# A change to a kernel

A Trainium2 kernel in raw Bass. Each change is traced through the code before it is run; then its result is given, and at the end why.

## The inputs

From the reference program:

~~~python
kernel_name = 'mk_conv_preact_d2_conv_nchw768_r2_ae757d'
~~~

The reference program's inputs, by name, type and shape:

~~~text
x: float32 [8, 384, 32, 32]
L0_conv_w_qkv: float32 [1152, 384]
L0_conv_w_proj: float32 [384, 384]
L0_conv_b_proj: float32 [384]
L1_conv_proj_w: float32 [384, 384, 3, 3]
L1_conv_proj_b: float32 [384]
L1_conv_off_w: float32 [18, 384, 3, 3]
L1_conv_off_b: float32 [18]
L1_conv_mask_w: float32 [9, 384, 3, 3]
L1_conv_mask_b: float32 [9]
L1_conv_gamma: float32 [384]
L1_conv_beta: float32 [384]
~~~

## The kernel

This version passes the check below. Parts that the changes do not touch are left out, as marked.

~~~python
import concourse.bass as bass
from concourse import mybir
from contextlib import ExitStack
import numpy as np
BATCH, CH, HW, PIX = 8, 384, 32, 1024
PART = 128
CT = CH // PART
HEADS, HD = 8, 48
PAIRS = HEADS // 2
HEAD_B = 64
PAIR_ROWS = HEAD_B + HD
QK_COLS = PAIR_ROWS + 1
# ... lines 13 to 20 left out
GRID_ROWS = list(range(POS_CH, LO_ROW)) + list(range(LO_ROW + POS_CH, LO_ROW + POS_CH + POS_CH + 1 - (LO_ROW - POS_CH)))
CONV_TILES = PART // LO_ROW
HALF = 512
QT = PIX // PART
TILE_ROWS = HW // QT
# ... lines 26 to 30 left out
P_BUFS, LAG = 4, 3
PAD = HW + 2
STEPS = HEADS * QT
UNITS = 2 * TAPS
# ... lines 35 to 49 left out
def row_windows(u, reach):
    half, _, ky = unit(u)
# ... lines 52 to 55 left out
def made(u, reach):
    out = []
    for g in range(BOX_X):
        x0, x1 = column_window(u, g, reach)
        rows = row_windows(u, reach)
        if reach == NEAR_OFF:
            first, second, third = rows
            groups = [[first, third], [second]]
# ... lines 64 to 69 left out
        for group in groups:
            segs, o = [], 0
            for r, lo, hi in group:
                segs.append((r, lo, hi, o))
                o += (hi - lo) * (x1 - x0)
            out.append((g, x0, x1, segs, o))
# ... lines 76 to 83 left out
    return divmod(u * per_unit(reach) + c + ring(reach), per_unit(reach))
GROUPS_AT, SHIFT_AT = 18, 20
STATS_AT = {4 + 2 * n: n for n in range(2 * CT)}
NORM_AT = {24: 0, 32: 1, 40: 2}
TRANSPOSE_AT = {38: ("oT", 0, 0), 39: ("oT", 0, 1), 54: ("oT", 1, 0), 55: ("oT", 1, 1), 61: ("oT", 2, 0)}
BIAS_AT = {12: (0,), 13: (1,), 14: (2,)}
Y_AT, Y_STATS_AT = TAPS + 1, TAPS + 2
READERS = {"v": "AD", "qk": "AD", "max": "D", "maxT": "A", "gn": "D", "oT": "AD", "proj": "D", "comb": "AD",
           "pos": "A", "mask": "D", "reach": "D", "hx": "A", "hy": "D"}
QK = [("qk", i, w, h) for i in range(PAIRS) for w in range(2) for h in range(2)]
MAXIMA = [("max", i, n) for i in range(PAIRS) for n in range(4 * QT)]
DRAIN = QK[0:LAG + 1]
GN_FILL = QK[LAG + 1:LAG + 3]
V_BANKS = (2, 0, 1, 3, 4, 5, 3, 4)
V_PRODUCTS = 3 * CT
def slot_fills():
    samples, convs, maxima, made = [[] for _ in range(UNITS)], [[] for _ in range(UNITS)], list(MAXIMA), list(QK[LAG + 3:])
    convs[0] = made[:2]
    made = made[2:]
    due = []
    for u in range(1, UNITS):
        samples[u], maxima = maxima[:4], maxima[4:]
        convs[u], due = due, []
        convs[u] += made[:2]
        made = made[2:]
        count = 2 if u < 5 else 4
        convs[u] += maxima[:count]
        maxima = maxima[count:]
        due = [("maxT", n[1]) for n in samples[u] + convs[u] if n[0] == "max" and n[2] == 4 * QT - 1]
    if maxima or made or due != [("maxT", PAIRS - 1)]:
        raise ValueError("all chunks must have a slot")
    return samples, convs
SAMPLE_FILL, CONV_FILL = slot_fills()
LAST_MAX = [u for i in range(2) for u in range(UNITS) if MAXIMA[(i + 1) * 4 * QT - 1] in SAMPLE_FILL[u] + CONV_FILL[u]]
ALONE_AT = {1: 1, LAST_MAX[0]: 2, LAST_MAX[1]: 3}
def beside(u, start):
    fills = CONV_FILL[u] if start else []
    if u + 2 >= UNITS:
        return fills
# ... lines 123 to 147 stand in the diff
    out += [("comb",), ("pos", 0), ("reach",), ("mask", 0), ("pos", 1), ("mask", 1)]
    return with_readers(out)
def tap_chunks(reach, start):
    out = [(("hx", 0, g), "A", 1) for g in range(BOX_X)]
    out += [(("hy", 0, c), "D", weight(reach)) for c in range(ring(reach))]
    for u in range(UNITS):
        for c in range(per_unit(reach)):
            if start and c < len(SAMPLE_FILL[u]):
                out += with_readers([SAMPLE_FILL[u][c]])
            nu, nc = ahead(u, c, reach)
            if nu < UNITS:
                if nc < BOX_X:
                    out.append((("hx", nu, nc), "A", 1))
                out.append((("hy", nu, nc), "D", weight(reach)))
        out += with_readers(beside(u, start))
    if start:
# ... lines 164 to 172 stand in the diff
class Section:
    def __init__(self, chunks, before, batch=0, banks=2):
        self.banks = banks
        self.chunks, self.follows, self.start = chunks, bool(before), len(before)
        self.index = {n: g for g, (n, _, _) in enumerate(chunks)}
        self.base = {w: batch * reads(PER_BATCH, w) + reads(before, w) for w in "FAD"}
    def at(self, name, who):
        return self.base[who] + reads(self.chunks[:self.index[name] + 1], who)
    def bank(self, name):
        return (self.start + self.index[name]) % self.banks
    def replaced(self, name):
        g = self.index[name] - self.banks
        if g >= 0:
            return [(w, self.base[w] + reads(self.chunks[:g + 1], w)) for w in self.chunks[g][1]]
# ... lines 187 to 202 stand in the diff
PER_P = UNITS * CT
PER_HATS, PER_SPLIT_HATS = UNITS, UNITS - 1
BOTH = HEAD_B + LO_ROW + TAPS
def build(nc, x, wqk, wv, wp, wd, wc, bias_p, bias_c, bias_d, gamma, beta, c16, grid, c32, out, x1_d, y_d):
    fp32, fp16, bf16 = mybir.dt.float32, mybir.dt.float16, mybir.dt.bfloat16
    ALU, ACT, AX = mybir.AluOpType, mybir.ActivationFunctionType, mybir.AxisListType
    ctx = ExitStack()
    with ctx:
        def sb(name, shape, dt):
            return ctx.enter_context(nc.sbuf_tensor(name, shape, dt))
        def sem(name):
            return ctx.enter_context(nc.semaphore(name))
        X1 = sb("X1", [128, CT, PIX], fp32)
        XA = sb("XA", [128, CT, 2, PIX], fp16)
        XB = sb("XB", [128, 2, CT, PIX], fp16)
        XP = sb("XP", [128, 2, CT, PAD, PAD], fp16)
        QK4 = sb("QK4", [128, 4, PAIRS, PIX], fp16)
        QH, QL, KH, KL = [QK4[:, n, :, :] for n in range(4)]
        QZ = sb("QZ", [128, 2, 2, PIX], fp16)
        VS = sb("VS", [128, QT, HEADS, VCOL + 1], fp16)
        P32 = sb("P32", [128, P_BUFS, PIX], fp32)
        PL = sb("PL", [128, P_BUFS, PIX], fp16)
        TAPW = CT * CH
        WALL = sb("WALL", [128, (2 * TAPS + 2) * TAPW], fp16)
        WQK = sb("WQK", [128, 2, CT, 2 * PAIRS, QK_COLS], fp16)
        WP = sb("WP", [128, 2, CT, CH], fp16)
        WC = sb("WC", [128, CT * TAPS, 2 * OFF_CH], fp16)
        SEL = sb("SEL", [128, 2 * TAPS + BOX_Y + BOX_X + 1, 128], fp16)
        C32 = sb("C32", [128, 128 + 128 + HEAD_B + 4], fp32)
        BIAS = sb("BIAS", [128, 4, CT], fp32)
        CBIAS = sb("CBIAS", [128, 2], fp32)
        MXP = sb("MXP", [128, 2, 2 * QT, 2], fp32)
        MX = sb("MX", [128, 2 * QT], fp32)
        MR = sb("MR", [2 * QT, 128], fp16)
        ORS = sb("ORS", [128, QT], fp32)
        ST6 = sb("ST6", [128, 6, 6], fp32)
        MV = sb("MV", [128, 2], fp32)
        GM = sb("GM", [128, 8], fp32)
        BST = sb("BST", [128, CT, 2 * BATCH, 6], fp32)
# ... lines 242 to 258 left out
        ON = XP[:, :, :, :, :].rearrange("p a t h w -> p (a t h w)")[:, 0:2 * CT * PIX].bitcast(fp32) \
            .rearrange("p (q c) -> p q c", q=QT)
# ... lines 261 to 275 left out
        O = [R6[:, 4 + n, 0:QT * (HD + 1)].rearrange("p (q d) -> p q d", q=QT) for n in range(2)]
# ... lines 277 to 306 left out
        p_low_dve = sem("p_low_dve")
        p_low_pool = sem("p_low_pool")
# ... lines 309 to 349 left out
        for t in range(CT):
            n = 2 * PAIRS * 2 * HD
            dst = [[WQK[:, hl, t, :, half * HEAD_B:half * HEAD_B + HD] for hl in range(2)] for half in range(2)]
            pieces.append((wqk[:, t * n:(t + 1) * n], n, dst))
        pieces.append((wv, TAPW, [[WALL[:, WVO + hl * TAPW:WVO + (hl + 1) * TAPW] for hl in range(2)]]))
        pieces.append((wp, TAPW, [[WP[:, hl, :, :].rearrange("p t n -> p (t n)") for hl in range(2)]]))
        pieces.append((wc, CT * TAPS * OFF_CH, [[WC[:, :, hl * OFF_CH:(hl + 1) * OFF_CH] for hl in range(2)]]))
        START_PIECES = CT + 1
        for n in range(TAPS):
            pieces.append((wd[:, n * TAPW:(n + 1) * TAPW], TAPW,
# ... lines 360 to 374 left out
        FINAL = [BATCH - 1] + list(range(BATCH - 1))
# ... lines 376 to 383 left out
        START_NAMES = [n for n, _, _ in START]
# ... lines 385 to 398 left out
            return {NEAR_OFF: near, MAX_OFF: far}
        def by_reach(eng, far, taps):
            with eng.If(far < 1):
                taps(NEAR_OFF)
            with eng.Else():
                taps(MAX_OFF)
        block = ctx.enter_context(nc.Block())
        @block.sync
        def _(sp):
            def load_x(b):
                sp.dma_start(X1F, x[bass.ds(b, 1), :, :].rearrange("a p n -> (a p) n")).then_inc(x_in, 16)
            def load_next(b):
                sp.dma_start(XR.rearrange("p t n -> p (t n)"),
                             x[bass.ds(b, 1), :, :].rearrange("a p n -> (a p) n")).then_inc(xa_in, 16)
            def maxima_row(i):
                for hd in range(2):
                    sp.dma_start(QH[hd * HEAD_B + MAX_ROW:hd * HEAD_B + MAX_ROW + 1, i, :],
                                 MR[hd * QT:(hd + 1) * QT, :]).then_inc(maxrow_in, 16)
            def load_piece(n):
                if n >= 3:
                    sp.wait_ge(w_low, n - 2)
                sp.dma_start(stage[n % 3][:, 0:pieces[n][1]], pieces[n][0]).then_inc(stage_in[n % 3], 16)
            for n in range(3):
                load_piece(n)
            load_next(0)
            sp.dma_start(C32[:, :], c32).then_inc(consts_in, 16)
            load_piece(3)
            sp.dma_start(SELF, c16).then_inc(consts_in, 16)
            for n, a in enumerate((bias_p, bias_d, gamma, beta)):
                sp.dma_start(BIAS[:, n, :], a).then_inc(consts_in, 16)
            sp.wait_ge(cleared, 1)
            for r in (0, HEAD_B):
                sp.dma_start(CBIAS[r:r + POS_CH, 0:1], bias_c[0:POS_CH, :]).then_inc(consts_in, 16)
                sp.dma_start(CBIAS[r + LO_ROW:r + LO_ROW + TAPS, 0:1], bias_c[POS_CH:OFF_CH, :]).then_inc(consts_in, 16)
            n = LO_ROW - POS_CH
            sp.dma_start(POSS[POS_CH:LO_ROW, :], grid[0:n, :]).then_inc(consts_in, 16)
            sp.dma_start(POSS[GRID_ROWS[n]:GRID_ROWS[-1] + 1, :], grid[n:POS_CH + 1, :]).then_inc(consts_in, 16)
            load_x(0)
            for n in range(START_PIECES, NP):
# ... lines 438 to 445 stand in the diff
                        sp.wait_ge(act_read, sec.at(QK[-1], "A"))
                        load_next(b)
            def batch(b, more):
                x1_done(b, False)
                sp.dma_start(x1_d[bass.ds(b, 1), :, :].rearrange("a p n -> (a p) n"), X1F).then_inc(x1_out, 16)
                sp.wait_ge(xn_ready, b * 3 + 3)
                sp.wait_ge(xph_ready, b * 3 + 3)
# ... lines 453 to 459 stand in the diff
            batch(BATCH - 2, False)
            x1_done(BATCH - 1, True)
            for k in range(1, min(XS, BATCH)):
                sp.dma_start(XF(k), x1_d[FINAL[k], :, :]).then_inc(xf_in[k % XS], 16)
            sp.wait_ge(y_stats, BATCH)
            if BATCH > 1:
                sp.wait_ge(y_out, BATCH * 16)
            for k in range(1, BATCH):
                if k >= 4:
                    sp.wait_ge(out_done[k % 4], 16 * (k // 4))
                sp.dma_start(YF(k), y_d[FINAL[k], :, :]).then_inc(yf_in[k % 4], 16)
                if k >= XS:
                    sp.wait_ge(added, k - XS + 1)
                    sp.dma_start(XF(k), x1_d[FINAL[k], :, :]).then_inc(xf_in[k % XS], 16)
        @block.gpsimd
        def _(pool):
            XPV = XP[:, :, :, :, :].rearrange("p a t h w -> p (a t) h w")
            def group_rstd(count):
                pool.wait_ge(gn_var, count)
                pool.tensor_tensor(GM[:, 4:5], GM[:, 3:4], MHALF, ALU.pow).then_inc(gn_rstd, 1)
            wqk_cols = WQK[:, :, :, :, :].rearrange("p a t m n -> p (a t m) n")
            pool.memset(wqk_cols[:, :, HD:HEAD_B], 0.0)
            pool.memset(wqk_cols[:, :, PAIR_ROWS:QK_COLS], 0.0)
            pool.memset(POSS[:, :], 0.0)
            pool.memset(QZ[:, :, :, :], 0.0)
            pool.memset(CBIAS[:, :], 0.0)
            pool.memset(RMX[:, :], 0.0)
            pool.memset(VS[:, :, :, 2 * HD:2 * HD + 1], 1.0).then_inc(cleared, 1)
            pool.memset(FMX[:, :], 0.0).then_inc(y_out, 16)
# ... lines 489 to 495 stand in the diff
                    if not final and s == GROUPS_AT + 1:
                        group_rstd(b * 2 + 2)
                pool.wait_ge(chunk_full, before_taps(b, final).at(("oT", CT - 1, 1), "F"))
                zeros = SEL[:, ZERO, 0:PAD].unsqueeze(1).to_broadcast([128, 2 * CT, PAD])
                pool.tensor_tensor(XPV[:, :, 0, :], zeros, zeros, ALU.add)
                pool.memset(XPV[:, :, PAD - 1, :], 0.0)
                for e in (0, PAD - 1):
                    last = pool.memset(XPV[:, :, 1:HW + 1, e], 0.0)
                last.then_inc(border_zero, 1)
                group_rstd(b * 2 + (2 if final else 3))
                def hat_halves(u, split_0, read_count):
                    v, low = TV[:, cols_of(u % 2)], H16
                    pool.wait_ge(dve_read, read_count)
                    pool.tensor_tensor(low, v, IS_LO.to_broadcast([128, HALF]), ALU.mult).then_inc(hats_scaled, 1)
                    pool.wait_ge(hats_scaled, split_0 + u)
                    pool.tensor_tensor(HL[:, u % 2, :], v, low, ALU.subtract).then_inc(hl_ready, 1)
                pool.wait_ge(reach_known, b + 1)
                pool.tensor_tensor(FMX[:, 1:2], FMX[:, 0:1], FMX[:, 0:1], ALU.add)
                far = pool.value_load(FAR[0:1, 0:1])
                secs = tap_sections(pool, b, final)
                m_0 = pool.snap(b * PER_M)
                split_0 = pool.snap(b * PER_SPLIT_HATS)
                mask_1 = pool.snap(before_taps(b, final).at(("mask", 1), "D"))
                def taps(reach):
                    sec = secs[reach]
                    def split_m(u, c):
                        o, cols = slot(u, c, reach), made(u, reach)[c][4]
                        pool.wait_ge(m_high, m_0 + (u * per_unit(reach) + c + 1) * weight(reach))
                        pool.tensor_tensor(MHL[:, 1, o:o + cols], M32[:, o:o + cols], MHL[:, 0, o:o + cols],
                                           ALU.subtract).then_inc(m_low, weight(reach))
                    hat_halves(1, split_0, mask_1)
                    for c in range(ring(reach)):
                        split_m(0, c)
                    for u in range(UNITS):
                        for c in range(per_unit(reach)):
                            nu, nc = ahead(u, c, reach)
                            if nu < UNITS:
                                split_m(nu, nc)
# ... lines 534 to 550 left out
        def _(act):
# ... lines 552 to 568 left out
            def read_chunk(name, sec, b):
# ... lines 570 to 573 left out
                if name[0] == "qk":
                    _, i, w, h = name
# ... lines 576 to 585 left out
                if name[0] == "maxT":
                    ps = chunk(sec, name)
                    if not (isinstance(b, int) and b == 0 and name[1] == 0):
                        act.wait_ge(maxrow_in, b * 32 * PAIRS + 32 * name[1])
                    act.activation(MR[:, :], ps[0:2 * QT, 0:128], ACT.Copy,
                                   scale=-1.0 / MAX_UNIT).then_inc(act_read, 1)
            def heads_alone(sec, i, b):
                if ("max", i - 2, 4 * QT - 1) in sec.index:
                    act.wait_ge(chunk_full, sec.at(("max", i - 2, 4 * QT - 1), "F"))
                if ("qk", i, 0, 1) in sec.index:
                    act.wait_ge(act_read, sec.at(("qk", i, 0, 1), "A"))
                for hd in range(2):
                    rows = slice(hd * HEAD_B, hd * HEAD_B + HD)
                    act.activation(QZ[rows, i % 2, hd, :], QH[rows, i, :], ACT.Copy).then_inc(q_alone, 1)
            act.wait_ge(cleared, 1)
            for n in range(START_PIECES):
                split_piece(n)
            act.wait_ge(consts_in, 16 * 12)
            act.wait_ge(half_bias, 1)
            act.wait_ge(gn_shift, 1)
            for t in range(CT):
                next_halves(t, 0)
            act.wait_ge(x_in, 16)
            for t in range(CT):
                bias_residual(t)
            sec, n = start_section(), START_PIECES
            for name in START_NAMES:
                read_chunk(name, sec, 0)
                if name[0] == "qk" and name[1] < 2 and name[2:] == (1, 1):
                    heads_alone(sec, name[1], 0)
                if name[0] == "maxT" and name[1] + 2 < PAIRS:
                    heads_alone(sec, name[1] + 2, 0)
                if name[0] in ("v", "qk") and n < NP:
                    split_piece(n)
                    n += 1
            def y_out_of_psum(b, half):
                act.wait_ge(y_full, b * 2 + half + 1)
                for t in (0, 2):
                    act.activation(YS[:, t, cols_of(half)], R6[:, CT + t, :], ACT.Identity,
                                   bias=BIAS[:, 1, t:t + 1], scale=W_UN).then_inc(y_act, 1)
            def after_taps(b):
                read_chunk(("maxT", PAIRS - 1), tap_section(b, NEAR_OFF), b + 1)
                act.wait_ge(y_act, b * 4 + 4)
                act.wait_ge(y_dve, b * 2 + 2)
                act.dma_start(y_d[bass.ds(b, 1), :, :].rearrange("a p n -> (a p) n"), YSF).then_inc(y_out, 16)
            def batch(b, first, final):
                sec = before_taps(b, final)
                if not first:
                    y_out_of_psum(b - 1, 1)
                for s in range(STEPS):
                    act.wait_ge(scores_full, b * STEPS + s + 1)
                    if s >= P_BUFS:
                        act.wait_ge(pv_done, b * STEPS + s - P_BUFS + 1)
# ... lines 639 to 646 stand in the diff
                        next_halves(NORM_AT[s], b + 1)
                if not final:
                    for name in DRAIN:
                        read_chunk(name, sec, b + 1)
                read_chunk(("oT", CT - 1, 1), sec, b)
                if not final:
                    heads_alone(sec, 0, b + 1)
                if not final:
                    read_chunk(GN_FILL[0], sec, b + 1)
                act.wait_ge(gn_shift, b * 2 + (2 if final else 3))
                for t in range(CT):
                    act.activation(in_boxes(XN[:, t, :]),
                                   X1[:, t, :].rearrange("p (y g x) -> p g y x", g=BOX_X, x=BOX_C), ACT.Identity,
                                   bias=GM[:, 5:6], scale=GM[:, 4:5]).then_inc(xn_ready, 1)
                    if t == 0 and not final:
                        read_chunk(GN_FILL[1], sec, b + 1)
                for t in range(CT):
                    act.wait_ge(xt_full, b * CT + t + 1)
                    for k in range(2):
                        act.activation(XT[:, 0, 4 * k:4 * k + 4, t * 128:(t + 1) * 128],
                                       R6[:, t % 2 * 2 + k, :].rearrange("p (j c) -> p j c", j=4),
                                       ACT.Copy).then_inc(xt_high, 1)
                for h in range(2):
                    act.wait_ge(conv_full, b * 2 + h + 1)
                    act.activation(CV[:, cols_of(h)], R6[:, 4 + h, :], ACT.Copy).then_inc(conv_read, 1)
                act.wait_ge(dve_read, sec.at(("comb",), "D"))
                act.activation(MSK, chunk(sec, ("comb",))[0:BOTH, :], ACT.Tanh, bias=CBIAS[0:BOTH, 1:2],
                               scale=0.5).then_inc(act_read, 1)
                act.wait_ge(act_read, sec.at(("comb",), "A"))
                def mask_high(h):
                    r = h * HEAD_B + LO_ROW
                    act.activation(POSS[MASK_ROW:MASK_ROW + TAPS, cols_of(h)], MSK[r:r + TAPS, :],
                                   ACT.Copy).then_inc(mask_high_done, 1)
                def v_halves(n):
                    act.wait_ge(v_full, b * QT + n + 1)
                    act.activation(VS[:, n, :, HD:2 * HD],
                                   R6[:, V_BANKS[n], 0:CH].rearrange("p (h d) -> p h d", d=HD),
                                   ACT.Copy, scale=W_UN).then_inc(v_high, 1)
                mask_high(0)
# ... lines 686 to 704 left out
                def taps(reach):
# ... lines 706 to 726 left out
                    for u in range(UNITS):
# ... lines 728 to 752 left out
                        if not final and u in ALONE_AT:
                            heads_alone(sec, ALONE_AT[u], b + 1)
# ... lines 755 to 773 left out
        def _(dve):
# ... lines 775 to 781 left out
            def expect(name, count):
                if chained[1] != count:
# ... lines 784 to 807 left out
            def group_shift(count):
                dve.wait_ge(gn_rstd, count)
# ... lines 810 to 814 left out
            def read_chunk(name, sec, b):
# ... lines 816 to 823 left out
                if name[0] == "qk":
                    _, i, w, h = name
# ... lines 826 to 830 left out
                if name[0] == "oT":
                    _, t, h = name
# ... lines 833 to 836 left out
                if name[0] == "max":
                    n = name[2]
                    dve.reduce_max(MXP[:, name[1] % 2, n // 2, n % 2:n % 2 + 1], chunk(sec, name)[:, :], AX.X).then_inc(dve_read, 1)
                    if n == 4 * QT - 1:
                        dve.wait_ge(dve_read, sec.at(name, "D"))
                        dve.reduce_max(MX[:, :], MXP[:, name[1] % 2, :, :], AX.X).then_inc(max_ready, 1)
            dve.wait_ge(cleared, 1)
            for n in range(START_PIECES):
                split_piece(n)
            dve.wait_ge(consts_in, 16 * 12)
            dve.tensor_scalar_mul(CBIAS[:, 1:2], CBIAS[:, 0:1], 0.5).then_inc(half_bias, 1)
            chain_from(0)
            dve.wait_ge(xa_in, 16)
            for n in range(6):
                last = half_stats(n, XR)
            partition_stats(last)
            sec, n = start_section(), START_PIECES
            read_chunk(("gn", 0), sec, 0)
            group_shift(1)
            for t in range(CT):
                next_lower(t, 0)
            for name in START_NAMES[1:]:
                read_chunk(name, sec, 0)
                if name[0] in ("v", "qk") and n < NP:
                    split_piece(n)
                    n += 1
            expect("START_LINKS", START_LINKS)
            def y_out_of_psum(b, half):
                dve.wait_ge(y_full, b * 2 + half + 1)
                dve.tensor_scalar(YS[:, 1, cols_of(half)], R6[:, CT + 1, :], W_UN, BIAS[:, 1, 1:2],
                                  ALU.mult, ALU.add).then_inc(y_dve, 1)
            def y_half_stats(b, half):
                dve.wait_ge(y_act, b * 4 + 2 * half + 2)
                dve.wait_ge(y_dve, b * 2 + half + 1)
                for t in range(CT):
                    last = dve.bn_stats(BST[:, t, bass.ds(b * 2 + half, 1), :].rearrange("p a s -> p (a s)"),
                                        YS[:, t, cols_of(half)])
                return last
            def after_taps(b):
                y_out_of_psum(b, 1)
                y_half_stats(b, 1).then_inc(y_stats, 1)
            def batch(b, first, final):
                if not first:
                    after_taps(b - 1)
                chain_from(b * BATCH_LINKS + START_LINKS)
# ... lines 882 to 888 stand in the diff
                    if not final:
                        if s in STATS_AT:
                            if STATS_AT[s] == 0:
                                dve.wait_ge(xa_in, b * 16 + 32)
                            last = half_stats(STATS_AT[s], XR)
                            if STATS_AT[s] == 5:
                                partition_stats(last)
                        if s == SHIFT_AT:
# ... lines 897 to 903 stand in the diff
                    if s >= LAG and (s - LAG) % QT == QT - 1:
                        block = (s - LAG) // QT
                        i, h = divmod(block, 2)
                        dve.wait_ge(pv_done, b * STEPS + s - LAG + 1)
                        if block == 0:
                            dve.wait_ge(y_out, b * 16 + 16)
                        link(dve.reciprocal(ORS[:, :], O[block % 2][:, :, HD]))
                        for hd in range(2):
                            head, rows = 2 * i + hd, slice(hd * 4, hd * 4 + 4)
                            last = dve.tensor_tensor(ON[:, 4 * h:4 * h + 4, head * HD:(head + 1) * HD],
                                                     O[block % 2][:, rows, 0:HD],
                                                     ORS[:, rows].unsqueeze(2).to_broadcast([128, 4, HD]), ALU.mult)
                        last.then_inc(o_norm, 1)
                if not final:
                    for name in DRAIN[LAG:]:
                        read_chunk(name, sec, b + 1)
                read_chunk(("oT", CT - 1, 1), sec, b)
                dve.wait_ge(x_biased, b * 3 + 3)
                for n in range(6):
                    t, h = divmod(n, 2)
                    dve.scalar_tensor_tensor(X1[:, t, cols_of(h)], chunk(sec, ("proj", t, h))[:, :], W_UN,
                                             X1[:, t, cols_of(h)], ALU.mult, ALU.add).then_inc(dve_read, 1)
                    dve.wait_ge(dve_read, sec.at(("proj", t, h), "D"))
                    last = half_stats(n, X1)
                partition_stats(last)
                if not final:
                    read_chunk(GN_FILL[0], sec, b + 1)
                group_var(("gn", 1), sec)
                group_shift(b * 2 + (2 if final else 3))
                dve.wait_ge(border_zero, b + 1)
                dve.wait_ge(gn_shift, b * 2 + (2 if final else 3))
                for t in range(CT):
                    dve.tensor_scalar(XP[:, 0, t, 1:HW + 1, 1:HW + 1], X1[:, t, :].rearrange("p (y x) -> p y x", x=HW),
                                      GM[:, 4:5], GM[:, 5:6], ALU.mult, ALU.add).then_inc(xph_ready, 1)
                if not final:
                    read_chunk(GN_FILL[1], sec, b + 1)
                def transposed_lower(t):
                    for k in range(2):
                        dve.wait_ge(xt_high, b * 2 * CT + 2 * t + k + 1)
# ... lines 943 to 972 left out
                def v_lower(n):
                    dve.wait_ge(v_high, b * QT + n + 1)
# ... lines 975 to 1005 left out
                def taps(reach):
                    sec = secs[reach]
                    def products_of_hats(u, c):
                        g, x0, x1, segs, _ = made(u, reach)[c]
# ... lines 1010 to 1014 left out
                        for _, lo, hi, at in segs:
# ... lines 1016 to 1075 left out
        def _(pe):
            def bank(sec, name):
                for w, count in sec.replaced(name):
                    pe.wait_ge(count_of[w], count)
# ... lines 1080 to 1084 left out
            def group_mean(name, sec, count):
                pe.wait_ge(gn_stats, count)
                pe.matmul(bank(sec, name)[:, 0:2], GMAT, MV[:, :], start=True, stop=True).then_inc(chunk_full, 1)
            def fill_chunk(name, sec, b):
# ... lines 1089 to 1099 left out
                if name[0] == "qk":
                    _, i, w, h = name
# ... lines 1102 to 1104 left out
                if name[0] == "max":
                    _, i, n = name
                    hd, q, h = n // (2 * QT), n // 2 % QT, n % 2
                    if n == 0:
                        made = sec.at(("qk", i, 1, 1), "A") if ("qk", i, 1, 1) in sec.index else sec.base["A"]
                        pe.wait_ge(act_read, made)
                        pe.wait_ge(q_alone, b * 2 * PAIRS + 2 * i + 2)
                    pe.matmul(bank(sec, name)[:, :], QZ[0:PAIR_ROWS, i % 2, hd, q * 128:(q + 1) * 128],
                              KH[0:PAIR_ROWS, i, cols_of(h)], start=True, stop=True).then_inc(chunk_full, 1)
                if name[0] == "oT":
                    _, t, h = name
                    last_head = ((t + 1) * 128 - 1) // HD
                    pe.wait_ge(o_norm, b * 2 * PAIRS + last_head // 2 * 2 + h + 1)
                    out = bank(sec, name)
                    for q in range(4):
                        last = pe.transpose(out[:, q * 128:(q + 1) * 128], ON[:, 4 * h + q, t * 128:(t + 1) * 128],
                                            IDENT)
                    last.then_inc(chunk_full, 1)
                if name[0] == "maxT":
                    pe.wait_ge(max_ready, b * PAIRS + name[1] + 1)
                    pe.transpose(bank(sec, name)[0:2 * QT, 0:128], MX[:, :], IDENT).then_inc(chunk_full, 1)
            pe.wait_ge(cleared, 1)
            pe.wait_ge(w_low, START_PIECES)
            pe.wait_ge(consts_in, 16 * 12)
            sec = start_section()
            for name in START_NAMES:
                fill_chunk(name, sec, 0)
            for who in "AD":
                pe.wait_ge(count_of[who], reads(START, who))
            for n in (4, 5):
                pe.matmul(R6[:, n, :], SEL[:, ZERO, :], SELF[:, 0:HALF], start=True, stop=True)
            pe.wait_ge(w_low, NP)
            def batch(b, first, final):
                sec = before_taps(b, final)
                def scores(s):
                    i, s16 = divmod(s, 2 * QT)
                    h, kt = divmod(s16, QT)
                    if s16 == 0:
                        pe.wait_ge(maxrow_in, b * 32 * PAIRS + 32 * (i + 1))
                    if s == 1 and not first:
                        pe.wait_ge(y_act, b * 4)
                        pe.wait_ge(y_dve, b * 2)
                    if s >= 2:
                        pe.wait_ge(p_exp, b * STEPS + s - 1)
                    for n, (k, q, rows) in enumerate(((KH, QH, HD + 1), (KL, QH, HD), (KH, QL, HD))):
                        for hd in range(2):
                            r = hd * HEAD_B
                            last = pe.matmul(ST[s % 2][:, cols_of(hd)],
                                             k[r:r + rows, i, kt * 128:(kt + 1) * 128],
                                             q[r:r + rows, i, cols_of(h)], start=(n == 0), stop=(n == 2))
# ... lines 1155 to 1164 stand in the diff
                        hd, q = divmod(n, 4)
                        head = block // 2 * 2 + hd
                        out, pixels = O[block % 2][:, n, :], slice(n * 128, (n + 1) * 128)
                        pe.matmul(out, high_view(s)[:, pixels], VS[:, kt, head, HD:VCOL],
                                  start=(kt == 0 and n == 0), stop=False, skip_group_check=True)
                        pe.matmul(out[:, 0:HD], high_view(s)[:, pixels], VS[:, kt, head, 0:HD],
                                  start=False, stop=False, skip_group_check=True)
                        last = pe.matmul(out, PL[:, s % P_BUFS, pixels], VS[:, kt, head, HD:VCOL],
                                         start=False, stop=(kt == QT - 1), skip_group_check=True)
                    last.then_inc(pv_done, 1)
# ... lines 1175 to 1181 stand in the diff
                                fill_chunk(name, sec, b)
                    elif not final:
                        fill_chunk(DRAIN[s - STEPS], sec, b + 1)
                    if s >= LAG:
                        pv(s - LAG)
                if not final:
                    fill_chunk(DRAIN[LAG], sec, b + 1)
                fill_chunk(("oT", CT - 1, 1), sec, b)
                pe.wait_ge(dve_read, sec.at(("oT", CT - 1, 1), "D"))
                for t in range(CT):
                    for h in range(2):
                        products(bank(sec, ("proj", t, h))[:, :],
                                 [(WP[:, wp_, k, t * 128:(t + 1) * 128], XB[:, xp_, k, cols_of(h)])
                                  for k in range(CT) for wp_, xp_ in ((0, 0), (0, 1), (1, 0))]).then_inc(chunk_full, 1)
                if not final:
                    fill_chunk(GN_FILL[0], sec, b + 1)
                group_mean(("gn", 1), sec, b * 2 + (2 if final else 3))
                if not final:
                    fill_chunk(GN_FILL[1], sec, b + 1)
                outs = [R6[:, 4 + h, :] for h in range(2)]
                shifts = [(t, kx, ky) for t in range(CT) for kx in range(KX) for ky in range(KY)]
                def transposed(t):
                    pe.wait_ge(xn_ready, b * 3 + t + 1)
                    if t == 2:
                        pe.wait_ge(xt_low, b * 2 * CT + 2)
                    for j in range(BOXES):
                        last = pe.transpose(R6[:, t % 2 * 2 + j // 4, j % 4 * 128:(j % 4 + 1) * 128],
                                            XN[:, t, j * 128:(j + 1) * 128], IDENT)
                    last.then_inc(xt_full, 1)
                for a, ready, w_parts in ((0, xph_ready, 2), (1, xpl_ready, 1)):
                    for h in range(2):
                        m = a * 2 * len(shifts)
                        for t, kx, ky in shifts:
                            if h == 0 and (kx, ky) == (0, 0):
                                if a == 0 and t < 2:
                                    transposed(t)
                                pe.wait_ge(ready, b * 3 + t + 1)
                            for part in range(w_parts):
                                row, r = h * (HW // 2) + ky, m % CONV_TILES * LO_ROW
# ... lines 1221 to 1229 left out
                v_free = {0: (xt_low, b * 2 * CT + 4), 1: (xt_low, b * 2 * CT + 2 * CT), 4: (conv_read, b * 2 + 1),
                          5: (conv_read, b * 2 + 2), 6: (v_low, b * QT + 4), 7: (v_low, b * QT + 5)}
                def next_v(n, first=0, end=V_PRODUCTS):
                    if first == 0 and n in v_free:
                        pe.wait_ge(*v_free[n])
                    for m in range(first, end):
# ... lines 1236 to 1276 left out
                def taps(reach):
# ... lines 1278 to 1289 left out
                    def y_hats(u, c):
                        g, x0, x1, segs, _ = made(u, reach)[c]
# ... lines 1292 to 1297 left out
                    def sample(u, c, x_part, m_part):
                        g, x0, x1, segs, _ = made(u, reach)[c]
# ... lines 1300 to 1308 left out
                    def convolve(u, first, end):
                        tap = u % TAPS * TAPW
                        for n in range(first, end):
                            part, (t, ct) = n // (CT * CT), divmod(n % (CT * CT), CT)
                            if n == 0:
                                if u == 0 and not final:
                                    pe.wait_ge(v_low, b * QT + QT)
# ... lines 1316 to 1339 left out
                    if not final:
                        pe.wait_ge(v_low, b * QT + 3)
# ... lines 1342 to 1384 left out
                fill_chunk(("maxT", PAIRS - 1), sec, b + 1)
# ... lines 1386 to 1424 left out
def kernel(x, L0_conv_w_qkv, L0_conv_w_proj, L0_conv_b_proj, L1_conv_proj_w, L1_conv_proj_b, L1_conv_off_w,
# ... lines 1426 to 1429 left out
    qkv = np.asarray(L0_conv_w_qkv).reshape(3, PAIRS, 2, HD, PART, CT)
# ... lines 1431 to 1463 left out
~~~

## The check

Each version is built for the chip and then run in the instruction-level simulator with its race detector on. The run must end, and the outputs must be finite and agree with the reference within bounds. A version can fail by a data race, a semaphore race, a deadlock, NaN or inf, wrong values, a read of memory that it has not written, or a refusal by the build. The simulator fills memory that was never written with NaN and refuses most reads of bytes that still belong to an earlier tile.

## Change 1, to the kernel above

~~~diff
--- before.py
+++ after.py
@@ -123,25 +123,30 @@
     return [("pos", u + 2)] + fills[:1] + [("mask", u + 2)] + fills[1:]
 def spots(n):
     return ([2, 6] + [13 + 13 * k // max(1, n - 2) for k in range(n - 2)])[:n]
-def step_chunks(s, start):
-    out = [TRANSPOSE_AT[s]] if s in TRANSPOSE_AT else []
+def first_fills():
+    maxima, fills, due = MAXIMA[4 * QT:], [[] for _ in range(STEPS)], []
+    for s in range(STEPS):
+        fills[s], due = due, []
+        count = 9 * (s + 1) // 4 - 9 * s // 4
+        due = [("maxT", n[1]) for n in maxima[:count] if n[2] == 4 * QT - 1]
+        fills[s], maxima = fills[s] + maxima[:count], maxima[count:]
+    return fills
+FIRST_FILL = first_fills()
+def step_chunks(s, start, first=False):
+    out = list(FIRST_FILL[s]) if first else []
+    out += [TRANSPOSE_AT[s]] if s in TRANSPOSE_AT else []
     return out + ([("gn", 0)] if start and s == GROUPS_AT else [])
 def with_readers(names):
     return [(n, READERS[n[0]], 1) for n in names]
 def start_chunks():
     out = [("gn", 0)] + [("v", n) for n in range(QT)] + QK[0:4]
-    maxima = list(MAXIMA)
+    maxima = MAXIMA[:4 * QT]
     for n in range(4, len(QK)):
         out += [QK[n]] + maxima[:3]
         maxima = maxima[3:]
-    for name in maxima:
-        out.append(name)
-    for i in range(PAIRS):
-        last = out.index(MAXIMA[4 * QT * (i + 1) - 1])
-        out.insert(min(last + 5, len(out)), ("maxT", i))
-    return with_readers(out)
-def batch_chunks(start):
-    out = sum((step_chunks(s, start) for s in range(STEPS)), [])
+    return with_readers(out + [("maxT", 0)])
+def batch_chunks(start, first=False):
+    out = sum((step_chunks(s, start, first) for s in range(STEPS)), [])
     out += (DRAIN if start else []) + [("oT", CT - 1, 1)]
     out += [("proj", t, h) for t in range(CT) for h in range(2)]
     out += (GN_FILL[:1] if start else []) + [("gn", 1)] + (GN_FILL[1:] if start else [])
@@ -164,9 +169,11 @@
         out += with_readers([("maxT", PAIRS - 1)])
     return out
 START = start_chunks()
-BEFORE_TAPS, LAST_BEFORE = batch_chunks(True), batch_chunks(False)
+FIRST_BEFORE, BEFORE_TAPS, LAST_BEFORE = batch_chunks(True, True), batch_chunks(True), batch_chunks(False)
 if (len(BEFORE_TAPS) + len(tap_chunks(NEAR_OFF, True))) % 2:
     BEFORE_TAPS = [(("pass", ""), "", 1)] + BEFORE_TAPS
+    FIRST_BEFORE = [(("pass", ""), "", 1)] + FIRST_BEFORE
+FIRST_MORE = sum((with_readers(fills) for fills in FIRST_FILL), [])
 PER_BATCH = BEFORE_TAPS + tap_chunks(NEAR_OFF, True)
 def reads(chunks, who):
     return sum(w for _, r, w in chunks if (r != "" if who == "F" else who in r))
@@ -187,16 +194,28 @@
         return [(w, self.base[w]) for w in "AD"] if self.follows else []
 def start_section():
     return Section(START, [], banks=START_BANKS)
+def is_first(b):
+    return isinstance(b, int) and b == 0
 def before_taps(b, final=False):
-    return Section(LAST_BEFORE if final else BEFORE_TAPS, START, b)
+    if is_first(b):
+        return Section(FIRST_BEFORE, START)
+    return Section(LAST_BEFORE if final else BEFORE_TAPS, START + FIRST_MORE, b)
 def tap_section(b, reach, final=False):
-    return Section(tap_chunks(reach, not final), START + (LAST_BEFORE if final else BEFORE_TAPS), b)
+    return Section(tap_chunks(reach, not final), START + FIRST_MORE + (LAST_BEFORE if final else BEFORE_TAPS), b)
 for _final in (False, True):
     for _who in "FAD":
         if reads(tap_chunks(NEAR_OFF, not _final), _who) != reads(tap_chunks(MAX_OFF, not _final), _who):
             raise ValueError("both reaches must count alike")
-DVE_STEPS = [s for s in range(STEPS) if s % 2 == 0]
-POOL_STEPS = [s for s in range(STEPS) if s not in DVE_STEPS]
+POOL_STEPS = [s for s in range(STEPS) if s % 2]
+FIRST_POOL = [s for s in range(STEPS) if (s % 3 if s < 44 else s % 2)]
+def pool_steps(b):
+    return FIRST_POOL if is_first(b) else POOL_STEPS
+def pool_lows(b, s):
+    earlier = 0 if is_first(b) else b * len(POOL_STEPS) + len(FIRST_POOL) - len(POOL_STEPS)
+    return earlier + pool_steps(b).index(s) + 1
+def dve_lows(b, s):
+    earlier = 0 if is_first(b) else b * (STEPS - len(POOL_STEPS)) + len(POOL_STEPS) - len(FIRST_POOL)
+    return earlier + [k for k in range(STEPS) if k not in pool_steps(b)].index(s) + 1
 START_LINKS, BATCH_LINKS = 3, 15
 GN_LINKS = 3
 PER_M = UNITS * UNIT_COUNT
@@ -438,8 +457,8 @@
                 load_piece(n)
             def x1_done(b, final):
                 sp.wait_ge(dve_read, before_taps(b, final).at(("proj", CT - 1, 1), "D"))
-            def rows_and_next(sec, b, more):
-                for i in range(PAIRS):
+            def rows_and_next(sec, b, more, pairs=range(PAIRS)):
+                for i in pairs:
                     sp.wait_ge(act_read, sec.at(("maxT", i), "A"))
                     maxima_row(i)
                     if i == 0 and more:
@@ -453,7 +472,8 @@
                 sp.wait_ge(x1_out, b * 16 + 16)
                 load_x(b + 1)
                 rows_and_next(tap_section(b, NEAR_OFF), b + 2, more)
-            rows_and_next(start_section(), 1, True)
+            rows_and_next(start_section(), 1, True, range(1))
+            rows_and_next(before_taps(0), 1, False, range(1, PAIRS))
             batch(0, True)
             with sp.Fori(1, BATCH - 2) as b:
                 batch(b, True)
@@ -489,7 +509,7 @@
             pool.wait_ge(consts_in, 16 * 12)
             group_rstd(1)
             def batch(b, final):
-                for s in POOL_STEPS:
+                for s in pool_steps(b):
                     pool.wait_ge(p_exp, b * STEPS + s + 1)
                     pool.tensor_tensor(PL[:, s % P_BUFS, :], P32[:, s % P_BUFS, :], high_view(s),
                                        ALU.subtract).then_inc(p_low_pool, 1)
@@ -639,8 +659,10 @@
                     act.activation(P32[:, s % P_BUFS, :], ST[s % 2], ACT.Exp, scale=SCALE).then_inc(p_exp, 1)
                     if s == 0 and not first:
                         after_taps(b - 1)
-                    for name in step_chunks(s, not final):
+                    for name in step_chunks(s, not final, is_first(b)):
                         read_chunk(name, sec, b)
+                        if name[0] == "maxT" and name[1] + 2 < PAIRS:
+                            heads_alone(sec, name[1] + 2, b)
                     if not final and s in NORM_AT:
                         if NORM_AT[s] == 0:
                             act.wait_ge(gn_shift, b * 2 + 2)
@@ -882,7 +904,7 @@
                 sec = before_taps(b, final)
                 for s in range(STEPS + LAG):
                     if s < STEPS:
-                        for name in step_chunks(s, not final):
+                        for name in step_chunks(s, not final, is_first(b)):
                             read_chunk(name, sec, b)
                     elif not final:
                         read_chunk(DRAIN[s - STEPS], sec, b + 1)
@@ -897,7 +919,7 @@
                             group_shift(b * 2 + 2)
                         if s - 1 in NORM_AT:
                             next_lower(NORM_AT[s - 1], b + 1)
-                    if s in DVE_STEPS:
+                    if s not in pool_steps(b):
                         dve.wait_ge(p_exp, b * STEPS + s + 1)
                         dve.tensor_tensor(PL[:, s % P_BUFS, :], P32[:, s % P_BUFS, :], high_view(s),
                                           ALU.subtract).then_inc(p_low_dve, 1)
@@ -1155,10 +1177,10 @@
                     last.then_inc(scores_full, 1)
                 def pv(s):
                     block, kt = divmod(s, QT)
-                    if s in POOL_STEPS:
-                        pe.wait_ge(p_low_pool, b * len(POOL_STEPS) + POOL_STEPS.index(s) + 1)
+                    if s in pool_steps(b):
+                        pe.wait_ge(p_low_pool, pool_lows(b, s))
                     else:
-                        pe.wait_ge(p_low_dve, b * len(DVE_STEPS) + DVE_STEPS.index(s) + 1)
+                        pe.wait_ge(p_low_dve, dve_lows(b, s))
                     if kt == 0 and block > 1:
                         pe.wait_ge(o_norm, b * 2 * PAIRS + block - 1)
                     for n in range(QT):
@@ -1175,7 +1197,7 @@
                 for s in range(STEPS + LAG):
                     if s < STEPS:
                         scores(s)
-                        for name in step_chunks(s, not final):
+                        for name in step_chunks(s, not final, is_first(b)):
                             if name[0] == "gn":
                                 group_mean(name, sec, b * 2 + 2)
                             else:
~~~

### Trace

1. Hunks in order.
- `first_fills`, `FIRST_FILL`, `step_chunks(.., first)`: the maxima of pairs 1 to 3 and their `maxT` become chunks of batch 0's steps.
- `start_chunks`: keeps `MAXIMA[:4 * QT]` and `("maxT", 0)`.
- `FIRST_BEFORE`, `FIRST_MORE`, `is_first`, `before_taps`, `tap_section`: bases and bank numbers of chunks (`chunk_full`, `act_read`, `dve_read`).
- `FIRST_POOL`, `pool_steps`, `pool_lows`, `dve_lows`: who writes `PL` in batch 0, and counts of `p_low_pool` and `p_low_dve`.
- SP: `rows_and_next` by pairs (`maxrow_in`, `QH` row, `MR`).
- Pool, DVE, ACT, PE loops: new lists; ACT adds `heads_alone` (`QZ`, `q_alone`).

2. Fill schedule. There are 96 maxima left, 2.25 per step. The running total is 9*(s+1)//4: 2 after s=0, 31 after s=13, 33 after s=14, 63 after s=27, 65 after s=28, 94 after s=41, 96 after s=42. Pair 1 ends at s=14, so `("maxT", 1)` is first in s=15. Pair 2 ends at s=28, `maxT` at 29. Pair 3 ends at s=42, `maxT` at 43. From s=44 the lists are empty. All 96+3 chunks are placed, and no `due` is lost.

3. Do the rows arrive before the scores? `scores(16)` waits `maxrow_in` 64, `scores(32)` 96, `scores(48)` 128. PE has filled `maxT` 1 in iteration 15, before it blocks at 16. ACT iteration 15 needs `scores_full` 16 and `pv_done` 12, which is pv(11), issued in PE iteration 14. ACT then copies `MR` and SP sends two DMAs. The same margin holds at 29 against 32 and 43 against 48. No cycle.

4. Start list. The loop runs n=4..15, 12 trips of up to 3 maxima; 32 are used up at n=14 (33 places). Then QK[15], then `("maxT", 0)`. Every qk and v chunk is still in START, so `split_piece` runs as often as before. `heads_alone(sec, 2, 0)` in START finds `("max", 0, 31)` and `("qk", 2, 0, 1)` in its index.

5. Bases. START plus `FIRST_BEFORE` is START + `BEFORE_TAPS` + 99 chunks. `tap_section(0)` uses START + `FIRST_MORE` + `BEFORE_TAPS`; `FIRST_MORE` holds the same 99 with the same readers. The start and reads agree for F, A and D. For b=1, base = PER_BATCH + START + FIRST_MORE, exactly what batch 0 leaves. Banks: `start` for b>=1 is len(START)+99, and PER_BATCH is made even, so the alternation continues. The "pass" is prepended to both lists only where that sum is odd. In `FIRST_BEFORE` index 0 and 1 have g<0 and wait `base` of A and D, meaning all START reads; PE also waits `reads(START, who)` before its first score. The change from START_BANKS to 2 is covered.

6. PSUM reuse inside a step: does the third chunk of a step hang? It waits for the DVE read of the first chunk of that step. DVE reads `step_chunks(s, ..)` at the head of iteration s, before its `PL` work. To get there it needs `p_exp` s from iteration s-1 at most, and `pv_done` s-3 at a block end, which is pv(s-4), issued by PE in iteration s-1. All lie before PE's fills of iteration s. Closed.

7. `QZ` slots. Pair 1's maxima (s=0..14) read `QZ[.., 1]`, written in START by `heads_alone(sec, 1, 0)`; PE waits `q_alone` 4. Pair 2 starts at s=14 and waits 6, given by ACT at `maxT` 0 in START. Pair 3 starts at s=28 (index 64) and waits 8, given by the added call at `("maxT", 1)` in iteration 15. That call first waits `chunk_full` at `("max", 1, 31)`, which is in `sec.index`, so the overwrite of `QZ[.., 1]` follows its readers. At `maxT` 2 and 3, name[1]+2 is 4 or 5, so no extra increment. In total 8, matching b*8 for batch 1.

8. Does `heads_alone(sec, 3, 0)` read `QH[rows, 3]` with no wait on ACT's own writes? `("qk", 3, 0, 1)` is not in `FIRST_BEFORE`, so that wait drops out. But ACT has waited `scores_full`, and PE issued those scores only after `pe.wait_ge(count_of[who], reads(START, who))` for A and D. The START writes had therefore completed. The rows read are 0..47 of each head. For the row DMAs, the scores' `HD + 1` row count points to MAX_ROW = 48, though its definition is left out; either way pair 3's row DMA comes only after `maxT` 3 at s=43. After the steps, `heads_alone(sec, 0, b + 1)` overwrites `QZ[.., 0]`; pair 2's matmuls ended at s=28, and later `scores_full` waits order it.

9. PE reads of K and Q for these maxima: `made` is `sec.base["A"]`, all START reads. DVE-made parts were waited as well.

10. `MX`, `MXP`, `MR`. DVE's last read of a pair waits `dve_read` at that name, then writes `MX` and increments `max_ready`; PE's `maxT` waits b*4+i+1 = 2, 3, 4. The next `MX` write follows a `chunk_full` wait for a chunk filled after `maxT` (the waiting head of `read_chunk` is left out, but START depended on it identically). PE completes matmuls in program order by the Trainium skill's TensorE page, so that count covers the transpose. `MXP` slot i%2 is rewritten two pairs later, after `max_ready` went through PE. `MR` is rewritten after `maxrow_in` >= 32, 64, 96.

11. `maxrow_in` with two DMAs in flight: the Trainium skill's DMA page warns that only a full count proves landing when increments share a semaphore. Each pair adds 32 and all waits are at multiples of 32. Pair i+1's DMAs are issued only after ACT read `maxT` i+1, itself after the full 32*(i+1). Sound.

12. SP order. It handles row 0, `load_next(1)`, then rows 1 to 3 in the batch 0 section, then `batch(0, True)`. Its first act there is `x1_done(0)`, which waits for proj, later than s=43. Nothing needed by steps 0..43 stands behind. The row-0 call still passes `more` True, so batch 1's input is loaded once, and `xa_in` 32 is met at s=4.

13. Pool and DVE lists. `if not final and s == GROUPS_AT + 1` needs 19 in the pool list, or `gn_rstd` would be missed. 19 % 3 is 1, so it is there. At s=20 DVE waits on it, having read step 20's chunks; Pool needs `p_exp` 20, available. FIRST_POOL has 29 (s<44: 44-15) plus 10 odd = 39; DVE has 25. `pool_lows(1, 1)` = 32+7+1 = 40; `dve_lows(1, 0)` = 32-7+1 = 26. Both continue correctly.

14. `PL` slot ownership now alternates: slot 0 at s=0 by DVE, at s=4 by Pool. Pool waits `p_exp` 5, ACT waited `pv_done` 1, PE waited `p_low_dve` 1. Ordered. The last changed steps, 44..63, are odd/even as before; `pv(63)` waits pool count 39.

15. Readers. ACT meets `max` names and DVE meets `maxT` names in `step_chunks`; both were already passed to `read_chunk` in START, so the left-out filter must handle them. Order within a step is one list for all engines. The calls of `batch(0, ..)` on the other engines are left out; SP's is a plain int, and the `isinstance(b, int)` guard fits that. Batch 1's `maxT` 0 in taps waits `maxrow_in` 128, reached.

16. Weighing. No fault found. The riskiest new access is ACT's overwrite of `QZ[.., 1]` for pair 3 during batch 0, closed by `act.wait_ge(chunk_full, sec.at(("max", i - 2, 4 * QT - 1), "F"))`, together with the START wait on PE. The Pool trigger at s=19 is closed by 19 % 3. The remaining doubt lies in left-out lines. The forecast is that it passes.

Verdict before the run: it passes the check (chance of passing: 88 in 100).

### Result

The version deadlocked.

~~~text
DeadlockException: Deadlock detected!
simulate(): machine quiescent with 42 timeline(s) still parked — deadlock:
  core 0 I-109: parked on SemWait { wait: SyncWait { sync_type: semaphore, id: 112, ant_name: Some("dve_read"), wait_mode: sem_ge_imm, wait_value: Some(170), wait_reg: None }, receive_overhead_ns: 0 }
  core 0 I-20070: parked on SemWait { wait: SyncWait { sync_type: semaphore, id: 112, ant_name: Some("dve_read"), wait_mode: sem_ge_imm, wait_value: Some(161), wait_reg: None }, receive_overhead_ns: 29 }
  core 0 I-3241: parked on SemWait { wait: SyncWait { sync_type: semaphore, id: 110, ant_name: Some("chunk_full"), wait_mode: sem_ge_imm, wait_value: Some(167), wait_reg: None }, receive_overhead_ns: 8 }
[cut]
~~~

## Trying a fix

The printed part shows waits for `dve_read` 170 and 161 and `chunk_full` 167; the rest is cut. START gives 57 DVE reads and 58 fills. Batch 0's steps add 102 and 105, making 159 and 163. So `dve_read` 161 is `DRAIN[1]`, which PE needs to refill its bank with `DRAIN[3]`; `chunk_full` 167 is that fill, likely awaited by ACT; 170 is the last `proj`, SP's `x1_done(0)`. DVE's loop runs over `range(STEPS + LAG)`. `DVE_STEPS` held nothing above 63, but the new `if s not in pool_steps(b):` is true at 64. DVE reads `DRAIN[0]`, then waits for `p_exp` 65, while ACT gives 64 in batch 0. The condition must again exclude the drain iterations, in every batch; the loop itself must keep them.

~~~diff
--- before.py
+++ after.py
@@ -920,5 +920,5 @@
                         if s - 1 in NORM_AT:
                             next_lower(NORM_AT[s - 1], b + 1)
-                    if s not in pool_steps(b):
+                    if s < STEPS and s not in pool_steps(b):
                         dve.wait_ge(p_exp, b * STEPS + s + 1)
                         dve.tensor_tensor(PL[:, s % P_BUFS, :], P32[:, s % P_BUFS, :], high_view(s),
~~~

With the bound, DVE makes 25 low parts in batch 0 and 32 later, as `dve_lows` counts, and iterations 64 to 66 only read chunks and normalise. `Pool` iterates its own list and `pv` stays below 64, so neither has the same slip. The reported counts show that batch 0's 64 steps of fills were completed. A second fault could still hide in the later batches' bases or a race, but those counts agree with the printed code. Chance of passing: 88 in 100.

The patched version passed the check.

The run confirms that the bound on DVE's guard cures the fault, and that no second one shows up in the check; the patched version was not run on a chip. The patch adds no wait and gives up no part of the change: batch 0 keeps its own fill list and its 39 to 25 split of the steps. The printed code shows no other place to mend, since Pool walks its list and `pv` gets only steps below 64.

## Why change 1 failed

The deciding rule comes from the code: an in-order queue stops at a wait that no reachable increment can meet. Before the change, the list `DVE_STEPS` itself kept the iterations past the last step out of the guarded body; a test for absence from another list gives no such bound. By the code a chip would hang too (not run).

The trace in hindsight. Step 13 went wrong, and step 14 left the same gap. Step 13 says "DVE has 25", the number of steps below `STEPS` outside `FIRST_POOL`. That is the count inside `dve_lows`, not the trips that pass the DVE guard, which are 28. Step 14's "44..63, are odd/even as before" is true, but the loop goes on to 66.

The assumption was that "not in the pool list" equals "in the DVE list". The removed line `DVE_STEPS = [s for s in range(STEPS) if s % 2 == 0]`, set beside `for s in range(STEPS + LAG)` and `DRAIN[s - STEPS]`, shows that it does not. Tracing the first trip past the steps would have exposed the wait.

Step 16's "No fault found" falls with it. The chunk, bank and `q_alone` counts of steps 2 to 7 survive a recount, and the patched version keeps those lines. Step 6 names the wrong reader for s=15 and s=29: the first chunk there is a `maxT`, which ACT reads, so the third fill waits for `act_read`. That slip is harmless, since what ACT's read at s=15 or s=29 needs, scores, `pv` and row DMAs among it, comes before that fill.

To carry over. When a membership test in a list is replaced by the negation of its complement, run the guard on every value of the enclosing loop, the drain trips past the list's range included, and compare each wait with the increments that exist.
